# A change to a kernel

A Trainium2 kernel in raw Bass. Each change is traced through the code before it is run; then its result is given, and at the end why.

## The inputs

From the reference program:

~~~python
kernel_name = 'mk_perceiver_d1_seqx_r2_6fbb17'
~~~

The reference program's inputs, by name, type and shape:

~~~text
x: float32 [4, 128, 512]
ctx_1024: float32 [4, 2048, 512]
L0_xattn_w_proj: float32 [512, 512]
L0_xattn_b_proj: float32 [512]
L0_attn_norm_w: float32 [512]
L0_attn_W_in: float32 [512, 192]
L0_attn_b_in: float32 [192]
L0_attn_W_x: float32 [64, 64]
L0_attn_b_x: float32 [64]
L0_attn_W_dt: float32 [64, 64]
L0_attn_b_dt: float32 [64]
L0_attn_W_out: float32 [64, 512]
L0_attn_b_out: float32 [512]
L0_ffn_gate_w: float32 [8, 512]
L0_ffn_gate_bias: float32 [8]
L0_ffn_w1: float32 [8, 512, 512]
L0_ffn_w3: float32 [8, 512, 512]
L0_ffn_w2: float32 [8, 512, 512]
L0_ffn_sw1: float32 [1024, 512]
L0_ffn_sw3: float32 [1024, 512]
L0_ffn_sw2: float32 [512, 1024]
~~~

## The kernel

This version passes the check below. Parts that the changes do not touch are left out, as marked.

~~~python
import concourse.bass as bass
from concourse import mybir
import numpy as np
F32 = mybir.dt.float32
I32 = mybir.dt.int32
F16 = mybir.dt.float16
U32 = mybir.dt.uint32
ALU = mybir.AluOpType
ACT = mybir.ActivationFunctionType
AX = mybir.AxisListType
P = 128
B = 4
D = 512
C = D // P
S = 2048
J = S // P
HD = 32
HG = P // HD
G = B * C
T = B * P
ST = 64
E = 8
K_TOP = 2
HS = J // 2
MB = HG * HG
KS = 3 * HD
KM = KS + 2
SC = float(HD) ** -0.5
EPS = 1e-5
WS = 16.0
NB = K_TOP * T // P + E - 1
NV = NB - E
ROWS = 1
STAGES = ([("shared", 0, it) for it in range(C)] + [("shared", 1, 0)] + [("block", k, 0) for k in range(NB)]
          + [("shared", 1, it) for it in range(1, C)])
FRONT = C + 1
STAGE_OF = {(kind, a, it): n for n, (kind, a, it) in enumerate(STAGES)}
def stage_of_block(k):
    return STAGE_OF["block", k, 0]
def seq_of_block(k):
    return 1 if k == 0 else k + 2
def seq_of_stage(n):
    kind, a, _ = STAGES[n]
    return seq_of_block(a) if kind == "block" else 2 * a
def home_of(q):
    return {0: 0, 1: 1, 2: 2}.get(q, (q - 1) % 2)
def splits_at(n):
    kind, k, it = STAGES[n]
    if kind == "shared":
        return {1: [(1, 0)], 2: [(1, 1), (2, 0)], 3: [(2, 1), (1, 2), (2, 2)], 4: [(3, 0)]}.get(n, [])
    return ([(seq_of_block(k + 1), m) for m in (1, 2) if k < NB - 1]
            + [(seq_of_block(k + 2), 0) for _ in range(1) if k + 2 < NB])
def build_program(nc, t, out):
    sb = nc.alloc_sbuf_tensor
    scoped = []
    def temp(name, shape, dt):
        h = nc.sbuf_tensor(name, shape, dt)
        scoped.append(h)
        return h.__enter__()
# ... lines 60 to 64 left out
    yg = big
    xr = wproj.bitcast(F16)
    wide = wproj.bitcast(F16).rearrange("p n (a z c) -> p n a z c", a=HG, z=2)
    zw, q0 = wide[:, 0:2, :, :, :], wide[:, 2:4, :, :, :]
    win = sb("win", [P, C, 4 * ST], F32)
    normw = sb("normw", [P, C], F32)
    biases = sb("biases", [P, 2, D], F32)
# ... lines 72 to 75 left out
    eps = sb("eps", [P, 2], F32)
# ... lines 77 to 81 left out
    one = sb("one", [P, P], F32)
    trih = sb("trih", [P, 2, P], F16)
    idf = sb("idf", [P, P], F32)
    idh = sb("idh", [P, P], F16)
# ... lines 86 to 94 left out
    r1 = sb("r1", [P, 3, B], F32)
# ... lines 96 to 105 left out
    kt = temp("kt", [P, 2, HG, S // 4], F32)
    kh = temp("kh", [P, 2, HG, S // 4], F16)
    kl = temp("kl", [P, 2, HG, S // 4], F16)
    kstk = temp("kstk", [KM, 2, HG, HG, S // 4], F16)
    third = wst[0:KM, 1, :, :, :].rearrange("p m c n -> p (m c n)").bitcast(F16)[:, 0:HG * S]
    stacks = [kstk[:, 0, :, :, :], kstk[:, 1, :, :, :],
              third.rearrange("p (q a s) -> p q a s", q=HG, a=HG)]
    v = temp("v", [P, 2, J, P], F32)
    pt = temp("pt", [P, 4, 2, HG, P], F32)
# ... lines 115 to 117 left out
    q2 = temp("q2", [KM, 2, HG, P], F16)
# ... lines 119 to 121 left out
    ones = temp("ones", [P, HD], F32)
# ... lines 123 to 152 left out
    xs_rows = nc.dram_tensor("xs_rows", (NB * P, 2 * D), F16, kind="Internal").ap()
    ys_rows = nc.dram_tensor("ys_rows", (NB * P, D), F32, kind="Internal").ap()
    xg, ye = x[:, 0:3, :].bitcast(F16), xn[:, 0:2, :]
    sil = win[:, :, :].rearrange("p (h c) n -> p h (c n)", h=2)
    bank = nc.alloc_psum_tensor("bank", [P, 8, 512], F32)
    def half_bank(n):
        return bank[:, n, :].bitcast(F16)
    sem = nc.alloc_semaphore
    consts = sem("consts_loaded")
    x_in = sem("x_loaded")
    x0_in = sem("x_first_batch_loaded")
    id_in = sem("identity_loaded")
    ones_in = sem("ones_rows_loaded")
    kt_in = [sem("kt_loaded_0"), sem("kt_loaded_1")]
    v_in = [sem("v_loaded_0"), sem("v_loaded_1")]
    k_rep = [[sem(f"k_stacked_{q}_{h}") for h in range(2)] for q in range(3)]
    split_hi = sem("split_hi")
    split_lo = sem("split_lo")
    lo_dve = sem("split_lo_by_vector")
    ones_set = sem("ones_set")
# ... lines 173 to 180 left out
    xs_lo = sem("queries_low")
    wide_hi = sem("wide_queries_high")
    wide_lo = sem("wide_queries_low")
    wq_ready = sem("wide_queries_transposed")
    wq_done = sem("wide_queries_copied")
    qT_ready = sem("queries_transposed")
    q1_done = sem("queries_copied")
    sh_ready = sem("shifted_transposed")
    q2_done = sem("shifted_copied")
    m_ready = sem("max_ring_filled")
    m_taken = sem("max_ring_taken")
    mx_step = sem("max_step")
    st_done = sem("scores_ready")
    exp_done = sem("exp_done")
# ... lines 195 to 229 left out
    one_set = sem("constants_set")
# ... lines 231 to 261 left out
    MAXIMA = (range(4, 8), range(8, 12), range(12, MB), range(0, 4))
    def block_of(k):
        h, k = divmod(k, 2 * HG)
        return k // 2, 2 * h + k % 2
    def queries_of(j):
        q = xn[:, :, :].rearrange("p b (c n) -> p (b c) n", c=C)[:, j, :].rearrange("p (a d) -> p a d", a=HG)
        return q, xs[:, j % 2, :, :]
    def maxima_in(i, p):
        j = i + 1 + p // 3
        return [(j, k) for k in MAXIMA[p] if j < G]
    def scores_in(i, p):
        return [n for n in (HS * i + 2 * p + 2, HS * i + 2 * p + 3) if n < HS * G]
    CONSTS = [(bproj[:, :], "bproj"), (bout[:, :], "bout"), (wproj[:, :, :], "wproj"), (win[:, :, :], "win"),
# ... lines 275 to 278 left out
    def stack_rows(eng, j, h, src, rows):
        for row in rows:
            for q in (2 * h, 2 * h + 1):
                eng.dma_start(stacks[j % 3][row:row + HD, q, :, :],
                              src[q * HD:(q + 1) * HD, j % 2, :, :]).then_inc(k_rep[j % 3][h], 16)
    @blk.sync
    def _(sp):
        def load_k(j):
            if j >= 2:
                sp.wait_ge(lo_dve, 2 if j < 4 else 3)
                if j > 2:
                    sp.wait_ge(split_lo, j - 2)
            sp.dma_start(kt[:, j % 2, :, :], t["keysT"][j]).then_inc(kt_in[j % 2], 16)
        def load_v(j):
            if j >= 2:
                sp.wait_ge(pv_done, HS * (j - 1))
            sp.dma_start(v[:, j % 2, :, :], t["vals"][j]).then_inc(v_in[j % 2], 16)
        def copies(j, h, src, rows):
            stack_rows(sp, j, h, src, rows)
        def stack(j, h):
            sp.wait_ge(split_hi, 2 * j + 2)
            if j >= 3:
                sp.wait_ge(st_done, HS * (j - 3) + HS // 2 * (h + 1))
            copies(j, h, kh, (0, 2 * HD))
            if j > 0:
                sp.wait_ge(split_lo, j)
            if j in (0, 2):
                sp.wait_ge(lo_dve, 2 if j == 0 else 3)
            copies(j, h, kl, (HD,))
        sp.dma_start(x[:, 0, :], t["x"][:, 0, :]).then_inc(x0_in, 16)
        load_k(0)
        sp.dma_start(idh[:, :], t["idh"]).then_inc(id_in, 16)
        load_k(1)
        sp.dma_start(kstk[KS:KM, :, :, :, :].rearrange("k b q a s -> k (b q a s)"),
                     t["ones"].rearrange("k b a s -> k (b a s)")).then_inc(ones_in, 16)
        sp.dma_start(third[KS:KM, :], t["ones"][:, 0, :, :].rearrange("k a s -> k (a s)")).then_inc(ones_in, 16)
        stack(0, 0)
        stack(0, 1)
        load_k(2)
        stack(1, 0)
        load_v(0)
        stack(1, 1)
        load_k(3)
        sp.dma_start(x[:, 1:B, :], t["x"][:, 1:B, :]).then_inc(x_in, 16)
        stack(2, 0)
        load_v(1)
        stack(2, 1)
        load_v(2)
        stack(3, 0)
        load_k(4)
        stack(3, 1)
        for i in range(G):
            if 0 < i < G - 4:
                load_k(i + 4)
            if 1 < i < G - 1:
                load_v(i + 1)
            if i == G - 4:
                for dst, name in CONSTS:
                    sp.dma_start(dst, t[name]).then_inc(consts, 16)
            if i in (G - 3, G - 2):
                for m in ((0,), (1, 2))[i - G + 3]:
                    sp.dma_start(wst[:, 0, m, :, :], t["ffw"][0, m]).then_inc(w_in[0][m], 16)
            if 0 < i < G - 3:
                stack(i + 3, 0)
# ... lines 343 to 349 left out
        def load_w(q, m, expert):
            sp.wait_ge(w_lo[m], q - 1)
            sp.dma_start(wst[:, q % 2, m, :, :], t["ffw"][expert, m]).then_inc(w_in[q % 2][m], 16)
# ... lines 353 to 362 left out
        def expert_of(k):
            return 2 + k if k < E else over[k - E] + 2
# ... lines 365 to 369 left out
        for b in range(B):
            sp.wait_ge(x3_done, b + 1)
            sp.dma_start(out[b], x1[:, b, :]).then_inc(stored, 16)
        sp.wait_ge(stored, 16 * B)
    NC = 16 * len(CONSTS)
    @blk.scalar
    def _(act):
        def split_keys(j, h):
            heads = slice(h * HG // 2, (h + 1) * HG // 2)
            if h == 0:
                act.wait_ge(kt_in[j % 2], 16 * (j // 2 + 1))
                if j >= 2:
                    for half in range(2):
                        act.wait_ge(k_rep[(j - 2) % 3][half], 16 * 6 * ((j - 2) // 3 + 1))
                    if j - 2 < ROWS:
                        act.wait_ge(m_ready, MB * (j - 1))
            act.activation(kh[:, j % 2, heads, :].rearrange("p a s -> p (a s)"),
                           kt[:, j % 2, heads, :].rearrange("p a s -> p (a s)"), ACT.Copy).then_inc(split_hi, 1)
        def root(ready, count, b0, b1):
            act.wait_ge(ready, count)
            act.activation(lnv[:, 0, b0:b1], mv[:, b0:b1, 1], ACT.Sqrt, bias=eps[:, 0:1]).then_inc(roots, 1)
        def wide_high(j):
            q, _ = queries_of(j)
            act.wait_ge(xn_done, 1)
            if j >= 2:
                act.wait_ge(wq_ready, j - 1)
            act.activation(zw[:, j % 2, :, 0, :].rearrange("p a (r d) -> p a r d", r=HG),
                           q.unsqueeze(2).broadcast_to([P, HG, HG, HD]), ACT.Copy).then_inc(wide_hi, 1)
        def take_wide(j):
            if j >= 2:
                act.wait_ge(m_ready, MB * (j - 1))
            act.wait_ge(wq_ready, j + 1)
            for half in range(2):
                act.activation(q0[:, j % 2, 2 * half:2 * half + 2, :, :].rearrange("k a z t -> k (a z t)"),
                               half_bank(6 + (j + 1) % 2)[:, 512 * half:512 * half + 512], ACT.Copy).then_inc(wq_done, 1)
        def take_queries(j):
            if j < ROWS:
                take_wide(j)
                return
            act.wait_ge(qT_ready, j - ROWS + 1)
            if j >= 2:
                act.wait_ge(m_ready, MB * (j - 1))
            act.activation(q1[:, j % 2, :, :], half_bank(6 + (j + 1) % 2)[0:KS, 512:1024]
                           .rearrange("k (a t) -> k a t", a=HG), ACT.Copy).then_inc(q1_done, 1)
        def take_shifted(j):
            act.wait_ge(sh_ready, j + 1)
            if j >= 2:
                act.wait_ge(st_done, HS * (j - 1))
            act.activation(q2[:, j % 2, :, :], half_bank(6 + j % 2)[0:KM, 512:1024]
                           .rearrange("k (a t) -> k a t", a=HG), ACT.Copy).then_inc(q2_done, 1)
        def queries_high(j):
            q, z = queries_of(j)
            act.wait_ge(xn_done, j // C + 1)
            if j >= 2:
                act.wait_ge(sh_ready, j - 1)
            act.activation(z[:, :, 0:2 * HD].rearrange("p a (r d) -> p a r d", r=2),
                           q.unsqueeze(2).broadcast_to([P, HG, 2, HD]), ACT.Copy).then_inc(xs_hi, 1)
        def exponent(n):
            act.wait_ge(st_done, n + 1)
            if n >= 4:
                act.wait_ge(pv_done, n - 3)
                act.wait_ge(add_done, n - 3)
            act.activation(pt[:, n % 4, :, :, :].rearrange("p j a t -> p (j a t)"),
                           bank[:, 2 * (n % 2):2 * (n % 2) + 2, :].rearrange("p j n -> p (j n)"),
                           ACT.Exp, scale=SC).then_inc(exp_done, 1)
        act.wait_ge(eps_set, 2)
        act.activation(r1[:, 0, 0:2], eps[:, :], ACT.Sqrt)
        root(ln1_var, 1, 0, 1)
        wide_high(0)
        for h in range(2):
            split_keys(0, h)
        take_queries(0)
        queries_high(0)
        queries_high(1)
        for h in range(2):
            split_keys(1, h)
        take_queries(1)
        act.activation(r1[:, 1, 0:2], eps[:, :], ACT.Exp)
        take_shifted(0)
        for n in range(2):
            exponent(n)
            split_keys(2, n)
        queries_high(2)
        def split_first(m):
            act.wait_ge(w_in[0][m], 16)
            if m == 0:
                act.wait_ge(split_lo, G - 1)
                for j in (G - 2, G - 1):
                    for half in range(2):
                        act.wait_ge(k_rep[j % 3][half], 16 * 6 * (j // 3 + 1))
            act.activation(ws[:, 0, 0, m, :, :].rearrange("p c n -> p (c n)"),
                           wst[:, 0, m, :, :].rearrange("p c n -> p (c n)"), ACT.Copy, scale=WS).then_inc(w_hi[m], 1)
        for i in range(G):
            for p in range(HS // 2):
# ... lines 464 to 466 left out
                    split_first(0)
                if p == 1 and i + 2 < G:
                    take_queries(i + 2)
                if p in ((2, 3) if i < 3 else (0, 1)) and i + 3 < G:
                    split_keys(i + 3, p % 2)
                if p == 2 and i + 1 < G:
                    take_shifted(i + 1)
# ... lines 474 to 479 left out
        def split_high(q, m):
            act.wait_ge(w_in[q % 2][m], 16 * (q // 2 + 1))
            if q >= 3:
                before = C - 1 if q == 3 else stage_of_block(q - 4)
                act.wait_ge((a_ready, b_ready, down_done)[m], before + 1)
            act.activation(ws[:, home_of(q), 0, m, :, :].rearrange("p c n -> p (c n)"),
                           wst[:, q % 2, m, :, :].rearrange("p c n -> p (c n)"), ACT.Copy, scale=WS)\
                .then_inc(w_hi[m], 1)
        def copy_high(b):
            act.wait_ge(h3T_ready, b + 1)
            act.activation(xh[:, :, b * P:(b + 1) * P], bank[:, b, :].rearrange("p (c n) -> p c n", c=C),
                           ACT.Copy).then_inc(xh_done, 1)
        def copy_normed(b):
            act.wait_ge(hnT_ready, b + 1)
            act.activation(hnT[:, :, b * P:(b + 1) * P], bank[:, 4 + b, :].rearrange("p (c n) -> p c n", c=C),
                           ACT.Copy).then_inc(hnT_act, 1)
# ... lines 496 to 526 left out
        def silu(n):
            act.wait_ge(a_ready, n + 1)
            if n >= 2:
                act.wait_ge(mul_done, n - 1)
            act.activation(sil[:, n % 2, :], bank[:, 6 if n == 1 else 4, :], ACT.Silu, scale=1.0 / WS)\
                .then_inc(sil_done, 1)
        def hidden_high(n):
            act.wait_ge(mul_done, n + 1)
            if n >= 2:
                act.wait_ge(down_done, n - 1)
            act.activation(hh[:, n % 2, :], hf[:, n % 2, :], ACT.Copy).then_inc(h_hi, 1)
        def copy_out(k):
            act.wait_ge(down_done, stage_of_block(k) + 1)
            if k >= 2:
                act.wait_ge(y_st[k % 2], 16 * (k // 2))
            act.activation(ye[:, k % 2, :], bank[:, 7, :], ACT.Copy, scale=1.0 / WS).then_inc(ye_done, 1)
# ... lines 543 to 553 left out
    def _(pool):
        def split_keys(j, a):
            if a % 2 == 0:
                pool.wait_ge(split_hi, 2 * j + a // 2 + 1)
            low = pool.tensor_tensor(kl[:, j % 2, a, :], kt[:, j % 2, a, :], kh[:, j % 2, a, :], ALU.subtract)
            if a == HG - 1:
                low.then_inc(split_lo, 1)
        pool.memset(eps[:, 0:1], EPS).then_inc(eps_set, 1)
        pool.memset(eps[:, 1:2], EPS * 1e-8).then_inc(eps_set, 1)
        pool.memset(ones[:, :], 1.0).then_inc(ones_set, 1)
        pool.memset(one[:, :], 1.0).then_inc(one_set, 1)
        pool.memset(trih[:, 1, :], 1.0).then_inc(one_set, 1)
        def queries_low(j):
            q, z = queries_of(j)
            pool.wait_ge(xs_hi, j + 1)
            pool.tensor_tensor(z[:, :, 2 * HD:KS], q, z[:, :, 0:HD], ALU.subtract).then_inc(xs_lo, 1)
        queries_low(0)
        queries_low(1)
        for a in range(HG):
            split_keys(1, a)
        queries_low(2)
        def pair_sum(n):
            pool.wait_ge(exp_done, n + 1)
            if n >= 4:
                pool.wait_ge(den_done, n - 3)
            pool.tensor_tensor(ps2[:, n % 4, :, :], pt[:, n % 4, 0, :, :], pt[:, n % 4, 1, :, :], ALU.add)\
                .then_inc(add_done, 1)
        def add_bias(b):
            pool.wait_ge(xn_done, B)
            pool.wait_ge(consts, NC)
            pool.tensor_tensor(x[:, b, :], x[:, b, :], bproj[:, :], ALU.add).then_inc(xb_done, 1)
        for i in range(G - 1):
            for hs in range(HS):
                pair_sum(HS * i + hs)
                if i == 0 and hs == 1:
                    for a in (2, 3):
                        split_keys(2, a)
                late = 2 * (i < 3)
                if hs in (3 + late, 5 + late) and i + 3 < G:
                    for a in ((0, 1) if hs == 3 + late else (2, 3)):
                        split_keys(i + 3, a)
# ... lines 595 to 608 left out
        def load_x(k):
            if k >= 3:
                pool.wait_ge(xt_ready, k - 2)
            pool.dma_start(xg[:, k % 3, :], xs_rows[k * P:(k + 1) * P, :]).then_inc(xg_in[k % 3], 16)
        def store_y(k):
            pool.wait_ge(ye_done, k + 1)
            pool.dma_start(ys_rows[k * P:(k + 1) * P, :], ye[:, k % 2, :]).then_inc(y_st[k % 2], 16)
# ... lines 616 to 638 left out
    def _(dve):
        links = [0]
        def link(ins):
            links[0] += 1
            ins.then_inc(chain, 1)
            dve.wait_ge(chain, links[0])
        def stats(src, b, done):
            link(dve.bn_stats(st6[:, b, :], src[:, b, :]))
            dve.bn_aggr(mv[:, b, :], st6[:, b, :]).then_inc(done, 1)
        def take_max(j, k):
            a, q = block_of(k)
            dve.wait_ge(m_ready, MB * j + k + 1)
            dve.tensor_reduce(mx[:, a, q:q + 1], bank[:, 4 + k % 2, :], AX.X, ALU.max).then_inc(m_taken, 1)
        def shift(j):
            dve.wait_ge(m_taken, MB * (j + 1))
            z = xs[:, j % 2, :, :]
            dve.tensor_reduce(z[:, :, KS:KS + 1], mx[:, :, :], AX.X, ALU.max, negate=True).then_inc(mx_step, 1)
            dve.tensor_reduce(negm[:, :, 0:1], mx[:, :, :], AX.X, ALU.max, negate=True).then_inc(mx_step, 1)
            dve.wait_ge(mx_step, 4 * j + 1)
            dve.tensor_reduce(negm[:, :, 1:2], z[:, :, KS:KS + 1], AX.X, ALU.max, negate=True).then_inc(mx_step, 1)
            dve.wait_ge(mx_step, 4 * j + 3)
            with nc.allow_low_precision(reason="the sum of two terms is exact and rounded once"):
                dve.tensor_reduce(z[:, :, KS + 1:KM], negm[:, :, :], AX.X, ALU.add).then_inc(mx_step, 1)
        def invert(i):
            dve.wait_ge(den_done, HS * (i + 1))
            if i > 0:
                dve.wait_ge(o_free, i)
            dve.reciprocal(rden[:, :], bank[:, 6 + i % 2, P:2 * P]).then_inc(o_rd, 1)
        def divide(i):
            dve.wait_ge(o_rd, i + 1)
            dve.tensor_tensor(ao[:, i, :], bank[:, 6 + i % 2, 0:P], rden[:, :], ALU.mult).then_inc(o_free, 1)
        def first_norm(b0, b1):
            for b in range(b0, b1):
                stats(x, b, ln1_var)
        def first_normed(b):
            dve.tensor_scalar(xn[:, b, :], x[:, b, :], mv[:, b, 0:1], lnv[:, 2, b:b + 1], ALU.subtract,
                              ALU.mult).then_inc(xn_done, 1)
        dve.wait_ge(x0_in, 16)
        first_norm(0, 1)
        def low_parts(j, h):
            dve.wait_ge(split_hi, 2 * j + h + 1)
            heads = slice(2 * h, 2 * h + 2)
            dve.tensor_tensor(kl[:, j % 2, heads, :], kt[:, j % 2, heads, :], kh[:, j % 2, heads, :], ALU.subtract)\
                .then_inc(lo_dve, 1)
        dve.wait_ge(roots, 1)
        link(dve.reciprocal(lnv[:, 2, 0:1], lnv[:, 0, 0:1]))
        first_normed(0)
        dve.wait_ge(xn_done, 1)
        dve.wait_ge(wide_hi, 1)
        dve.tensor_tensor(zw[:, 0, :, 1, :].rearrange("p a (r d) -> p a r d", r=HG),
                          queries_of(0)[0].unsqueeze(2).broadcast_to([P, HG, HG, HD]),
                          zw[:, 0, :, 0, :].rearrange("p a (r d) -> p a r d", r=HG), ALU.subtract).then_inc(wide_lo, 1)
        low_parts(0, 0)
        low_parts(0, 1)
        for k in range(0, MB, 2):
            a, q = block_of(k)
            dve.wait_ge(m_ready, k + 2)
            pair = 2 * (k // 2 % 3)
            dve.tensor_reduce(mx[:, a, q:q + 2], bank[:, pair:pair + 2, :], AX.X, ALU.max).then_inc(m_taken, 2)
        shift(0)
        for j, k in maxima_in(-1, 3):
            take_max(j, k)
        def scale_win():
            dve.wait_ge(consts, NC)
            for c in range(C):
                dve.tensor_scalar(win[:, c, :], win[:, c, :], normw[:, c:c + 1], None, ALU.mult)\
                    .then_inc(win_done, 1)
        def split_low(q, m):
            dve.wait_ge(w_hi[m], q + 1)
            dve.scalar_tensor_tensor(ws[:, home_of(q), 1, m, :, :].rearrange("p c n -> p (c n)"),
                                     wst[:, q % 2, m, :, :].rearrange("p c n -> p (c n)"), WS,
                                     ws[:, home_of(q), 0, m, :, :].rearrange("p c n -> p (c n)"),
                                     ALU.mult, ALU.subtract).then_inc(w_lo[m], 1)
        def make_constants():
            dve.wait_ge(one_set, 2)
            dve.tensor_scalar(starts[:, :], iota[:, :], float(P), None, ALU.mult)
            link(dve.tensor_tensor_scan(upper[:, :], one[:, :], idf[:, :], 0.0, ALU.mult, ALU.add))
            dve.tensor_tensor(trih[:, 0, :], upper[:, :], idf[:, :], ALU.subtract).then_inc(tri_done, 1)
            link(dve.tensor_copy(gwh[:, :, 0:E], gwt[:, :, :]))
            dve.tensor_tensor(gwh[:, :, E:2 * E], gwt[:, :, :], gwh[:, :, 0:E], ALU.subtract).then_inc(gw_split, 1)
        def pair_sum(n):
            dve.wait_ge(add_done, n)
            dve.wait_ge(exp_done, n + 1)
            dve.wait_ge(den_done, n - 3)
            dve.tensor_tensor(ps2[:, n % 4, :, :], pt[:, n % 4, 0, :, :], pt[:, n % 4, 1, :, :], ALU.add)\
                .then_inc(add_done, 1)
        for i in range(G):
            for p in range(HS // 2):
# ... lines 727 to 746 left out
                    scale_win()
                if i == G - 1 and p == 1:
                    make_constants()
                if p == 0 and i == 0:
                    low_parts(2, 0)
        invert(G - 1)
        divide(G - 1)
        split_low(0, 0)
# ... lines 755 to 787 left out
        def third_norm(b):
            dve.wait_ge(roots, 11 + b)
            link(dve.reciprocal(lnv[:, 2, b:b + 1], lnv[:, 0, b:b + 1]))
            dve.tensor_scalar(xn[:, b, :], x2[:, b, :], mv[:, b, 0:1], lnv[:, 2, b:b + 1], ALU.subtract,
                              ALU.mult).then_inc(h3_done, 1)
        def split_tokens(b):
            dve.wait_ge(xh_done, b + 1)
            dve.tensor_tensor(xl[:, :, b * P:(b + 1) * P], bank[:, b, :].rearrange("p (c n) -> p c n", c=C),
                              xh[:, :, b * P:(b + 1) * P], ALU.subtract).then_inc(xl_done, 1)
# ... lines 797 to 812 left out
        def over_e(col):
            return r1[:, col, :].unsqueeze(2).broadcast_to([P, B, E])
# ... lines 815 to 835 left out
            def per_token(row):
                return row.unsqueeze(1).broadcast_to([P, B, E])
# ... lines 838 to 864 left out
        def gated(n):
            dve.wait_ge(sil_done, n + 1)
            dve.wait_ge(b_ready, n + 1)
            dve.scalar_tensor_tensor(hf[:, n % 2, :], bank[:, 7 if n == 1 else 5, :], 1.0 / WS, sil[:, n % 2, :],
                                     ALU.mult, ALU.mult).then_inc(mul_done, 1)
        def hidden_low(n):
            dve.wait_ge(h_hi, n + 1)
            dve.tensor_tensor(hl[:, n % 2, :], hf[:, n % 2, :], hh[:, n % 2, :], ALU.subtract).then_inc(h_lo, 1)
        def slots(k):
            dve.wait_ge(xt_ready, k + 1)
            if k >= 2:
                dve.wait_ge(b_ready, stage_of_block(k - 2) + 1)
            dve.tensor_copy(xt[:, k % 2, :, :], half_bank(6).rearrange("p (c n) -> p c n", c=2 * C)).then_inc(xt_done, 1)
        choose_experts()
        def combine(b):
            dve.wait_ge(yg_in[b], 16 * K_TOP)
            link(dve.scalar_tensor_tensor(x2[:, b, :], yg[:, K_TOP * b, :], gk[:, 0, b:b + 1], x2[:, b, :], ALU.mult,
                                          ALU.add))
            link(dve.scalar_tensor_tensor(x2[:, b, :], yg[:, K_TOP * b + 1, :], gk[:, 1, b:b + 1], x2[:, b, :],
                                          ALU.mult, ALU.add))
        def finish(b):
            dve.wait_ge(y_ready, b + 1)
            dve.scalar_tensor_tensor(x1[:, b, :], bank[:, b, :], 1.0 / WS, x2[:, b, :], ALU.mult, ALU.add)\
                .then_inc(x3_done, 1)
# ... lines 889 to 915 left out
        finish(B - 1)
    @blk.tensor
    def _(pe):
        def wide_queries(j):
            pe.wait_ge(wide_lo, j + 1)
            for n in range(2 * HG):
                mm = pe.transpose(half_bank(6 + (j + 1) % 2)[:, n * P:(n + 1) * P], zw[:, j % 2, n // 2, n % 2, :],
                                  idh[:, :])
            mm.then_inc(wq_ready, 1)
        def queries(j):
            if j < ROWS:
                wide_queries(j)
                return
            pe.wait_ge(xs_lo, j + 1)
            if j >= 3:
                pe.wait_ge(o_free, j - 2)
            for a in range(HG):
                mm = pe.transpose(half_bank(6 + (j + 1) % 2)[0:KS, 512 + a * P:512 + (a + 1) * P],
                                  xs[:, j % 2, a, 0:KS], idh[:, :])
            mm.then_inc(qT_ready, 1)
        def max_scores(j, k):
            a, q = block_of(k)
            if k == 0:
                pe.wait_ge(q1_done, j - ROWS + 1)
            if k % (2 * HG) == 0:
                pe.wait_ge(k_rep[j % 3][k // (2 * HG)], 16 * 6 * (j // 3 + 1))
            pe.wait_ge(m_taken, MB * j + k - 1)
            pe.matmul(bank[:, 4 + k % 2, :], q1[:, j % 2, a, :], stacks[j % 3][0:KS, q, a, :],
                      start=True, stop=True).then_inc(m_ready, 1)
        def max_pair(j, k):
            a, q = block_of(k)
            pe.wait_ge(wq_done, 2 * j + a // 2 + 1)
            pe.wait_ge(split_hi, 2 * j + a // 2 + 1)
            if k >= 6:
                pe.wait_ge(m_taken, k - 4)
            home = k % 6
            for n, (z, keys) in enumerate(((0, kh), (1, kh), (0, kl))):
                if n == 2:
                    pe.wait_ge(lo_dve, a // 2 + 1)
                for d in range(2):
                    lanes = slice((q + d) * HD, (q + d + 1) * HD)
                    mm = pe.matmul(bank[:, home + d, :], q0[lanes, j % 2, a, z, :], keys[lanes, j % 2, a, :],
                                   start=(n == 0), stop=(n == 2))
                    if n == 2:
                        mm.then_inc(m_ready, 1)
        def shifted(j):
            pe.wait_ge(mx_step, 4 * j + 4)
            if j < ROWS:
                pe.wait_ge(xs_lo, j + 1)
            following = min(j + 1, G - 1)
            if following < ROWS:
                pe.wait_ge(wq_done, 2 * following + 2)
            else:
                pe.wait_ge(q1_done, following - ROWS + 1)
            for a in range(HG):
                mm = pe.transpose(half_bank(6 + j % 2)[0:KM, 512 + a * P:512 + (a + 1) * P], xs[:, j % 2, a, :],
                                  idh[:, :])
            mm.then_inc(sh_ready, 1)
        def scores(n):
            i, hs = divmod(n, HS)
            if hs == 0:
                pe.wait_ge(q2_done, i + 1)
            if i < ROWS and hs % (HS // 2) == 0:
                pe.wait_ge(k_rep[i % 3][hs // (HS // 2)], 16 * 6 * (i // 3 + 1))
            if n >= 2:
                pe.wait_ge(exp_done, n - 1)
            for j in range(2):
                tile = 2 * hs + j
                for a in range(HG):
                    mm = pe.matmul(bank[:, 2 * (n % 2) + j, a * P:(a + 1) * P],
                                   stacks[i % 3][:, tile // 4, a, tile % 4 * P:(tile % 4 + 1) * P], q2[:, i % 2, a, :],
                                   start=True, stop=True)
            mm.then_inc(st_done, 1)
        def values(n):
            i, hs = divmod(n, HS)
            pe.wait_ge(exp_done, n + 1)
            if hs == 0:
                pe.wait_ge(v_in[i % 2], 16 * (i // 2 + 1))
                if i >= 2:
                    pe.wait_ge(o_free, i - 1)
            for j in range(2):
                tile = 2 * hs + j
                for a in range(HG):
                    mm = pe.matmul(bank[a * HD:(a + 1) * HD, 6 + i % 2, 0:P], v[:, i % 2, tile, a * HD:(a + 1) * HD],
                                   pt[:, n % 4, j, a, :], start=(tile == 0), stop=(tile == J - 1),
                                   skip_group_check=True)
            mm.then_inc(pv_done, 1)
        def denominators(n):
            i, hs = divmod(n, HS)
            pe.wait_ge(add_done, n + 1)
            for a in range(HG):
                mm = pe.matmul(bank[a * HD:(a + 1) * HD, 6 + i % 2, P:2 * P], ones[:, :], ps2[:, n % 4, a, :],
                               start=False, stop=(hs == HS - 1), skip_group_check=True)
            mm.then_inc(den_done, 1)
        pe.wait_ge(ones_set, 1)
        pe.wait_ge(id_in, 16)
        def keep_busy(count):
            for _ in range(count):
                pe.matmul(bank[:, 7, 0:P], one[:, :], one[:, :], start=True, stop=True)
        pe.wait_ge(one_set, 1)
        keep_busy(20)
        queries(0)
        for k in range(0, MB, 2):
            max_pair(0, k)
        queries(1)
        keep_busy(6)
        shifted(0)
        def first_products(i, p):
            tenants = maxima_in(i, p)
            for a, n in enumerate(scores_in(i, p)):
                for j, k in tenants[a:a + 1]:
                    max_scores(j, k)
                if p == 1 and a == 1 and i + 2 < G:
                    queries(i + 2)
                scores(n)
            for j, k in tenants[2:]:
                max_scores(j, k)
        def second_products(i, p):
            done = [HS * i + 2 * p, HS * i + 2 * p + 1]
            for n in (done[0] - 2, done[1] - 2):
                if n >= 0:
                    denominators(n)
            for n in done:
                values(n)
# ... lines 1040 to 1062 left out
        def project(b):
            pe.wait_ge(o_free, C * (b + 1))
            for c in range(C):
                mm = pe.matmul(bank[:, b, :], ao[:, C * b + c, :], wproj[:, c, :], start=(c == 0), stop=(c == C - 1))
            mm.then_inc(proj_done, 1)
        def transpose_normed(b):
            pe.wait_ge(hn_done, b + 1)
            for c in range(C):
                mm = pe.transpose(bank[:, 4 + b, c * P:(c + 1) * P], hn[:, b, c * P:(c + 1) * P], idf[:, :])
            mm.then_inc(hnT_ready, 1)
        def scan_in(b0, b1, n, columns, ready):
            pe.wait_ge(hnT_act, b1)
            part = slice(b0 * P, b1 * P)
            for c in range(C):
                mm = pe.matmul(bank[:, n, part], win[:, c, columns], hnT[:, c, part], start=(c == 0),
                               stop=(c == C - 1))
            mm.then_inc(ready, 1)
        UZ, GG = slice(0, 2 * ST), slice(2 * ST, 4 * ST)
# ... lines 1081 to 1133 left out
        def transpose_slots(k):
            pe.wait_ge(xg_in[k % 3], 16 * (k // 3 + 1))
            pe.wait_ge(xt_done, k) if k else pe.wait_ge(mul_done, 2)
            for c in range(2 * C):
                mm = pe.transpose(half_bank(6)[:, c * P:(c + 1) * P], xg[:, k % 3, c * P:(c + 1) * P], idh[:, :])
            mm.then_inc(xt_ready, 1)
        def transpose_tokens(b):
            pe.wait_ge(h3_done, b + 1)
            for c in range(C):
                mm = pe.transpose(bank[:, b, c * P:(c + 1) * P], xn[:, b, c * P:(c + 1) * P], idf[:, :])
            mm.then_inc(h3T_ready, 1)
        FIRST, SECOND = slice(0, T // 2), slice(T // 2, T)
# ... lines 1146 to 1228 left out
def kernel(**inputs):
# ... lines 1230 to 1233 left out
    def rows(w):
        w = w.reshape(*w.shape[:-2], w.shape[-2] // P, P, w.shape[-1])
        return np.moveaxis(w, -2, -3)
    def spread(row):
        return np.broadcast_to(row, (P, *row.shape))
# ... lines 1239 to 1244 left out
    for n, part in enumerate((a["attn_b_in"][P:], a["attn_b_x"], a["attn_b_dt"])):
# ... lines 1246 to 1270 left out
    for name, arr in arrays.items():
        arr = np.ascontiguousarray(arr)
        feed[f"in_{name}"] = arr
        aps[name] = nc.dram_tensor(f"in_{name}", arr.shape, mybir.dt.from_np(arr.dtype), kind="ExternalInput").ap()
    out = nc.dram_tensor("out_0", (B, P, D), F32, kind="ExternalOutput").ap()
# ... lines 1276 to 1279 left out
~~~

## The check

Each version is built for the chip and then run in the instruction-level simulator with its race detector on. The run must end, and the outputs must be finite and agree with the reference within bounds. A version can fail by a data race, a semaphore race, a deadlock, NaN or inf, wrong values, a read of memory that it has not written, or a refusal by the build. The simulator fills memory that was never written with NaN and refuses most reads of bytes that still belong to an earlier tile.

## Change 1, to the kernel above

~~~diff
--- before.py
+++ after.py
@@ -30,7 +30,6 @@
 WS = 16.0
 NB = K_TOP * T // P + E - 1
 NV = NB - E
-ROWS = 1
 STAGES = ([("shared", 0, it) for it in range(C)] + [("shared", 1, 0)] + [("block", k, 0) for k in range(NB)]
           + [("shared", 1, it) for it in range(1, C)])
 FRONT = C + 1
@@ -65,7 +64,7 @@
     yg = big
     xr = wproj.bitcast(F16)
     wide = wproj.bitcast(F16).rearrange("p n (a z c) -> p n a z c", a=HG, z=2)
-    zw, q0 = wide[:, 0:2, :, :, :], wide[:, 2:4, :, :, :]
+    zw, q0, q2w = wide[:, 0, :, :, :], wide[:, 1, :, :, :], wide[:, 2, :, 0, :]
     win = sb("win", [P, C, 4 * ST], F32)
     normw = sb("normw", [P, C], F32)
     biases = sb("biases", [P, 2, D], F32)
@@ -106,9 +105,10 @@
     kt = temp("kt", [P, 2, HG, S // 4], F32)
     kh = temp("kh", [P, 2, HG, S // 4], F16)
     kl = temp("kl", [P, 2, HG, S // 4], F16)
-    kstk = temp("kstk", [KM, 2, HG, HG, S // 4], F16)
+    kstk = temp("kstk", [P, 2, HG, HG, S // 4], F16)
     third = wst[0:KM, 1, :, :, :].rearrange("p m c n -> p (m c n)").bitcast(F16)[:, 0:HG * S]
-    stacks = [kstk[:, 0, :, :, :], kstk[:, 1, :, :, :],
+    kh0, kl0 = kstk[:, 0, 0, :, :], kstk[:, 0, 1, :, :]
+    stacks = [kstk[0:KM, 0, :, :, :], kstk[0:KM, 1, :, :, :],
               third.rearrange("p (q a s) -> p q a s", q=HG, a=HG)]
     v = temp("v", [P, 2, J, P], F32)
     pt = temp("pt", [P, 4, 2, HG, P], F32)
@@ -181,6 +181,7 @@
     xs_lo = sem("queries_low")
     wide_hi = sem("wide_queries_high")
     wide_lo = sem("wide_queries_low")
+    shift_spread = sem("first_shift_spread")
     wq_ready = sem("wide_queries_transposed")
     wq_done = sem("wide_queries_copied")
     qT_ready = sem("queries_transposed")
@@ -266,6 +267,10 @@
     def queries_of(j):
         q = xn[:, :, :].rearrange("p b (c n) -> p (b c) n", c=C)[:, j, :].rearrange("p (a d) -> p a d", a=HG)
         return q, xs[:, j % 2, :, :]
+    def copied(j):
+        return 16 * 6 * (j // 3 + (j % 3 > 0))
+    def tile_of(i, hs, j):
+        return 2 * hs + j if i else C * (2 * (hs % 2) + j) + hs // 2
     def maxima_in(i, p):
         j = i + 1 + p // 3
         return [(j, k) for k in MAXIMA[p] if j < G]
@@ -285,9 +290,7 @@
     def _(sp):
         def load_k(j):
             if j >= 2:
-                sp.wait_ge(lo_dve, 2 if j < 4 else 3)
-                if j > 2:
-                    sp.wait_ge(split_lo, j - 2)
+                sp.wait_ge(split_lo, j - 2) if j > 2 else sp.wait_ge(lo_dve, 2)
             sp.dma_start(kt[:, j % 2, :, :], t["keysT"][j]).then_inc(kt_in[j % 2], 16)
         def load_v(j):
             if j >= 2:
@@ -298,35 +301,32 @@
         def stack(j, h):
             sp.wait_ge(split_hi, 2 * j + 2)
             if j >= 3:
-                sp.wait_ge(st_done, HS * (j - 3) + HS // 2 * (h + 1))
+                sp.wait_ge(st_done, HS * (j - 3) + HS // 2 * (h + 1 if j > 3 else 2))
             copies(j, h, kh, (0, 2 * HD))
-            if j > 0:
-                sp.wait_ge(split_lo, j)
-            if j in (0, 2):
-                sp.wait_ge(lo_dve, 2 if j == 0 else 3)
+            sp.wait_ge(split_lo, j)
             copies(j, h, kl, (HD,))
         sp.dma_start(x[:, 0, :], t["x"][:, 0, :]).then_inc(x0_in, 16)
         load_k(0)
         sp.dma_start(idh[:, :], t["idh"]).then_inc(id_in, 16)
+        def ones_rows(stack):
+            sp.dma_start(stack, t["ones"][:, 0, :, :].rearrange("k a s -> k (a s)")).then_inc(ones_in, 16)
         load_k(1)
-        sp.dma_start(kstk[KS:KM, :, :, :, :].rearrange("k b q a s -> k (b q a s)"),
-                     t["ones"].rearrange("k b a s -> k (b a s)")).then_inc(ones_in, 16)
-        sp.dma_start(third[KS:KM, :], t["ones"][:, 0, :, :].rearrange("k a s -> k (a s)")).then_inc(ones_in, 16)
-        stack(0, 0)
-        stack(0, 1)
+        ones_rows(stacks[1][KS:KM, :, :, :].rearrange("k q a s -> k (q a s)"))
+        ones_rows(third[KS:KM, :])
         load_k(2)
         stack(1, 0)
         load_v(0)
         stack(1, 1)
         load_k(3)
-        sp.dma_start(x[:, 1:B, :], t["x"][:, 1:B, :]).then_inc(x_in, 16)
         stack(2, 0)
         load_v(1)
         stack(2, 1)
+        sp.dma_start(x[:, 1:B, :], t["x"][:, 1:B, :]).then_inc(x_in, 16)
+        load_k(4)
         load_v(2)
         stack(3, 0)
-        load_k(4)
         stack(3, 1)
+        ones_rows(stacks[0][KS:KM, :, :, :].rearrange("k q a s -> k (q a s)"))
         for i in range(G):
             if 0 < i < G - 4:
                 load_k(i + 4)
@@ -378,41 +378,36 @@
             heads = slice(h * HG // 2, (h + 1) * HG // 2)
             if h == 0:
                 act.wait_ge(kt_in[j % 2], 16 * (j // 2 + 1))
-                if j >= 2:
+                if j >= 3:
                     for half in range(2):
-                        act.wait_ge(k_rep[(j - 2) % 3][half], 16 * 6 * ((j - 2) // 3 + 1))
-                    if j - 2 < ROWS:
-                        act.wait_ge(m_ready, MB * (j - 1))
-            act.activation(kh[:, j % 2, heads, :].rearrange("p a s -> p (a s)"),
+                        act.wait_ge(k_rep[(j - 2) % 3][half], copied(j - 2))
+            keys = kh[:, j % 2, heads, :] if j else kh0[:, heads, :]
+            act.activation(keys.rearrange("p a s -> p (a s)"),
                            kt[:, j % 2, heads, :].rearrange("p a s -> p (a s)"), ACT.Copy).then_inc(split_hi, 1)
         def root(ready, count, b0, b1):
             act.wait_ge(ready, count)
             act.activation(lnv[:, 0, b0:b1], mv[:, b0:b1, 1], ACT.Sqrt, bias=eps[:, 0:1]).then_inc(roots, 1)
-        def wide_high(j):
-            q, _ = queries_of(j)
+        def wide_high():
             act.wait_ge(xn_done, 1)
-            if j >= 2:
-                act.wait_ge(wq_ready, j - 1)
-            act.activation(zw[:, j % 2, :, 0, :].rearrange("p a (r d) -> p a r d", r=HG),
-                           q.unsqueeze(2).broadcast_to([P, HG, HG, HD]), ACT.Copy).then_inc(wide_hi, 1)
-        def take_wide(j):
-            if j >= 2:
-                act.wait_ge(m_ready, MB * (j - 1))
-            act.wait_ge(wq_ready, j + 1)
+            act.activation(zw[:, :, 0, :].rearrange("p a (r d) -> p a r d", r=HG),
+                           queries_of(0)[0].unsqueeze(2).broadcast_to([P, HG, HG, HD]), ACT.Copy).then_inc(wide_hi, 1)
+        def take_wide():
+            act.wait_ge(wq_ready, 1)
             for half in range(2):
-                act.activation(q0[:, j % 2, 2 * half:2 * half + 2, :, :].rearrange("k a z t -> k (a z t)"),
-                               half_bank(6 + (j + 1) % 2)[:, 512 * half:512 * half + 512], ACT.Copy).then_inc(wq_done, 1)
+                act.activation(q0[:, 2 * half:2 * half + 2, :, :].rearrange("k a z t -> k (a z t)"),
+                               half_bank(7)[:, 512 * half:512 * half + 512], ACT.Copy).then_inc(wq_done, 1)
         def take_queries(j):
-            if j < ROWS:
-                take_wide(j)
-                return
-            act.wait_ge(qT_ready, j - ROWS + 1)
+            act.wait_ge(qT_ready, j)
             if j >= 2:
                 act.wait_ge(m_ready, MB * (j - 1))
             act.activation(q1[:, j % 2, :, :], half_bank(6 + (j + 1) % 2)[0:KS, 512:1024]
                            .rearrange("k (a t) -> k a t", a=HG), ACT.Copy).then_inc(q1_done, 1)
         def take_shifted(j):
             act.wait_ge(sh_ready, j + 1)
+            if j == 0:
+                act.activation(q2w, half_bank(6)[:, 512:1024].rearrange("k (a t) -> k a t", a=HG), ACT.Copy)\
+                    .then_inc(q2_done, 1)
+                return
             if j >= 2:
                 act.wait_ge(st_done, HS * (j - 1))
             act.activation(q2[:, j % 2, :, :], half_bank(6 + j % 2)[0:KM, 512:1024]
@@ -435,20 +430,21 @@
         act.wait_ge(eps_set, 2)
         act.activation(r1[:, 0, 0:2], eps[:, :], ACT.Sqrt)
         root(ln1_var, 1, 0, 1)
-        wide_high(0)
+        wide_high()
         for h in range(2):
             split_keys(0, h)
-        take_queries(0)
+        take_wide()
         queries_high(0)
         queries_high(1)
         for h in range(2):
             split_keys(1, h)
+        for h in range(2):
+            split_keys(2, h)
+        act.activation(r1[:, 1, 0:2], eps[:, :], ACT.Exp)
         take_queries(1)
-        act.activation(r1[:, 1, 0:2], eps[:, :], ACT.Exp)
         take_shifted(0)
-        for n in range(2):
-            exponent(n)
-            split_keys(2, n)
+        exponent(0)
+        exponent(1)
         queries_high(2)
         def split_first(m):
             act.wait_ge(w_in[0][m], 16)
@@ -456,7 +452,7 @@
                 act.wait_ge(split_lo, G - 1)
                 for j in (G - 2, G - 1):
                     for half in range(2):
-                        act.wait_ge(k_rep[j % 3][half], 16 * 6 * (j // 3 + 1))
+                        act.wait_ge(k_rep[j % 3][half], copied(j))
             act.activation(ws[:, 0, 0, m, :, :].rearrange("p c n -> p (c n)"),
                            wst[:, 0, m, :, :].rearrange("p c n -> p (c n)"), ACT.Copy, scale=WS).then_inc(w_hi[m], 1)
         for i in range(G):
@@ -467,7 +463,7 @@
                     split_first(0)
                 if p == 1 and i + 2 < G:
                     take_queries(i + 2)
-                if p in ((2, 3) if i < 3 else (0, 1)) and i + 3 < G:
+                if p in ((2, 3) if i < 2 else (0, 1)) and i + 3 < G:
                     split_keys(i + 3, p % 2)
                 if p == 2 and i + 1 < G:
                     take_shifted(i + 1)
@@ -569,8 +565,9 @@
             pool.tensor_tensor(z[:, :, 2 * HD:KS], q, z[:, :, 0:HD], ALU.subtract).then_inc(xs_lo, 1)
         queries_low(0)
         queries_low(1)
-        for a in range(HG):
-            split_keys(1, a)
+        for j in (1, 2):
+            for a in range(HG):
+                split_keys(j, a)
         queries_low(2)
         def pair_sum(n):
             pool.wait_ge(exp_done, n + 1)
@@ -585,10 +582,7 @@
         for i in range(G - 1):
             for hs in range(HS):
                 pair_sum(HS * i + hs)
-                if i == 0 and hs == 1:
-                    for a in (2, 3):
-                        split_keys(2, a)
-                late = 2 * (i < 3)
+                late = 2 * (i < 2)
                 if hs in (3 + late, 5 + late) and i + 3 < G:
                     for a in ((0, 1) if hs == 3 + late else (2, 3)):
                         split_keys(i + 3, a)
@@ -675,27 +669,28 @@
                               ALU.mult).then_inc(xn_done, 1)
         dve.wait_ge(x0_in, 16)
         first_norm(0, 1)
-        def low_parts(j, h):
-            dve.wait_ge(split_hi, 2 * j + h + 1)
-            heads = slice(2 * h, 2 * h + 2)
-            dve.tensor_tensor(kl[:, j % 2, heads, :], kt[:, j % 2, heads, :], kh[:, j % 2, heads, :], ALU.subtract)\
-                .then_inc(lo_dve, 1)
         dve.wait_ge(roots, 1)
         link(dve.reciprocal(lnv[:, 2, 0:1], lnv[:, 0, 0:1]))
         first_normed(0)
         dve.wait_ge(xn_done, 1)
         dve.wait_ge(wide_hi, 1)
-        dve.tensor_tensor(zw[:, 0, :, 1, :].rearrange("p a (r d) -> p a r d", r=HG),
+        dve.tensor_tensor(zw[:, :, 1, :].rearrange("p a (r d) -> p a r d", r=HG),
                           queries_of(0)[0].unsqueeze(2).broadcast_to([P, HG, HG, HD]),
-                          zw[:, 0, :, 0, :].rearrange("p a (r d) -> p a r d", r=HG), ALU.subtract).then_inc(wide_lo, 1)
-        low_parts(0, 0)
-        low_parts(0, 1)
+                          zw[:, :, 0, :].rearrange("p a (r d) -> p a r d", r=HG), ALU.subtract).then_inc(wide_lo, 1)
+        for h in range(2):
+            heads = slice(2 * h, 2 * h + 2)
+            dve.wait_ge(split_hi, h + 1)
+            dve.tensor_tensor(kl0[:, heads, :], kt[:, 0, heads, :], kh0[:, heads, :], ALU.subtract).then_inc(lo_dve, 1)
         for k in range(0, MB, 2):
             a, q = block_of(k)
             dve.wait_ge(m_ready, k + 2)
             pair = 2 * (k // 2 % 3)
             dve.tensor_reduce(mx[:, a, q:q + 2], bank[:, pair:pair + 2, :], AX.X, ALU.max).then_inc(m_taken, 2)
         shift(0)
+        dve.wait_ge(mx_step, 4)
+        dve.wait_ge(wq_ready, 1)
+        dve.tensor_copy(zw[:, :, 0, :].rearrange("p a (r d) -> p a r d", r=HG)[:, :, :, 0:2],
+                        queries_of(0)[1][:, :, KS:KM].unsqueeze(2).broadcast_to([P, HG, HG, 2])).then_inc(shift_spread, 1)
         for j, k in maxima_in(-1, 3):
             take_max(j, k)
         def scale_win():
@@ -747,8 +742,6 @@
                     scale_win()
                 if i == G - 1 and p == 1:
                     make_constants()
-                if p == 0 and i == 0:
-                    low_parts(2, 0)
         invert(G - 1)
         divide(G - 1)
         split_low(0, 0)
@@ -916,16 +909,7 @@
         finish(B - 1)
     @blk.tensor
     def _(pe):
-        def wide_queries(j):
-            pe.wait_ge(wide_lo, j + 1)
-            for n in range(2 * HG):
-                mm = pe.transpose(half_bank(6 + (j + 1) % 2)[:, n * P:(n + 1) * P], zw[:, j % 2, n // 2, n % 2, :],
-                                  idh[:, :])
-            mm.then_inc(wq_ready, 1)
         def queries(j):
-            if j < ROWS:
-                wide_queries(j)
-                return
             pe.wait_ge(xs_lo, j + 1)
             if j >= 3:
                 pe.wait_ge(o_free, j - 2)
@@ -936,47 +920,74 @@
         def max_scores(j, k):
             a, q = block_of(k)
             if k == 0:
-                pe.wait_ge(q1_done, j - ROWS + 1)
+                pe.wait_ge(q1_done, j)
             if k % (2 * HG) == 0:
-                pe.wait_ge(k_rep[j % 3][k // (2 * HG)], 16 * 6 * (j // 3 + 1))
+                pe.wait_ge(k_rep[j % 3][k // (2 * HG)], copied(j))
             pe.wait_ge(m_taken, MB * j + k - 1)
             pe.matmul(bank[:, 4 + k % 2, :], q1[:, j % 2, a, :], stacks[j % 3][0:KS, q, a, :],
                       start=True, stop=True).then_inc(m_ready, 1)
-        def max_pair(j, k):
+        def wide_queries():
+            pe.wait_ge(wide_lo, 1)
+            for n in range(2 * HG):
+                mm = pe.transpose(half_bank(7)[:, n * P:(n + 1) * P], zw[:, n // 2, n % 2, :], idh[:, :])
+            mm.then_inc(wq_ready, 1)
+        def first_maxima(k):
             a, q = block_of(k)
-            pe.wait_ge(wq_done, 2 * j + a // 2 + 1)
-            pe.wait_ge(split_hi, 2 * j + a // 2 + 1)
+            pe.wait_ge(wq_done, a // 2 + 1)
+            pe.wait_ge(split_hi, a // 2 + 1)
             if k >= 6:
                 pe.wait_ge(m_taken, k - 4)
-            home = k % 6
-            for n, (z, keys) in enumerate(((0, kh), (1, kh), (0, kl))):
+            for n, (z, keys) in enumerate(((0, kh0), (1, kh0), (0, kl0))):
                 if n == 2:
                     pe.wait_ge(lo_dve, a // 2 + 1)
                 for d in range(2):
                     lanes = slice((q + d) * HD, (q + d + 1) * HD)
-                    mm = pe.matmul(bank[:, home + d, :], q0[lanes, j % 2, a, z, :], keys[lanes, j % 2, a, :],
+                    mm = pe.matmul(bank[:, k % 6 + d, :], q0[lanes, a, z, :], keys[lanes, a, :],
                                    start=(n == 0), stop=(n == 2))
                     if n == 2:
                         mm.then_inc(m_ready, 1)
+        def first_scores(n):
+            if n == 0:
+                pe.wait_ge(q2_done, 1)
+                pe.wait_ge(one_set, 2)
+            if n >= 2:
+                pe.wait_ge(exp_done, n - 1)
+            part = slice(n // 2 * P, (n // 2 + 1) * P)
+            for a in range(HG):
+                for m, (z, keys) in enumerate(((0, kh0), (0, kl0), (1, kh0))):
+                    for j in range(2):
+                        q = 2 * (n % 2) + j
+                        lanes = slice(q * HD, (q + 1) * HD)
+                        pe.matmul(bank[:, 2 * (n % 2) + j, a * P:(a + 1) * P], keys[lanes, a, part],
+                                  q0[lanes, a, z, :], start=(m == 0), stop=False)
+                for j in range(2):
+                    q = 2 * (n % 2) + j
+                    lanes = slice(q * HD, q * HD + 2)
+                    mm = pe.matmul(bank[:, q, a * P:(a + 1) * P], trih[lanes, 1, :], q2w[lanes, a, :], start=False,
+                                   stop=True)
+            mm.then_inc(st_done, 1)
+        def first_shifted():
+            pe.wait_ge(shift_spread, 1)
+            pe.wait_ge(q1_done, 1)
+            for a in range(HG):
+                mm = pe.transpose(half_bank(6)[:, 512 + a * P:512 + (a + 1) * P], zw[:, a, 0, :], idh[:, :])
+            mm.then_inc(sh_ready, 1)
         def shifted(j):
             pe.wait_ge(mx_step, 4 * j + 4)
-            if j < ROWS:
-                pe.wait_ge(xs_lo, j + 1)
-            following = min(j + 1, G - 1)
-            if following < ROWS:
-                pe.wait_ge(wq_done, 2 * following + 2)
-            else:
-                pe.wait_ge(q1_done, following - ROWS + 1)
+            pe.wait_ge(q1_done, min(j + 1, G - 1))
             for a in range(HG):
                 mm = pe.transpose(half_bank(6 + j % 2)[0:KM, 512 + a * P:512 + (a + 1) * P], xs[:, j % 2, a, :],
                                   idh[:, :])
             mm.then_inc(sh_ready, 1)
         def scores(n):
             i, hs = divmod(n, HS)
+            if i == 0:
+                first_scores(n)
+                return
             if hs == 0:
                 pe.wait_ge(q2_done, i + 1)
-            if i < ROWS and hs % (HS // 2) == 0:
-                pe.wait_ge(k_rep[i % 3][hs // (HS // 2)], 16 * 6 * (i // 3 + 1))
+            if n == 3 * HS:
+                pe.wait_ge(ones_in, 48)
             if n >= 2:
                 pe.wait_ge(exp_done, n - 1)
             for j in range(2):
@@ -994,7 +1005,7 @@
                 if i >= 2:
                     pe.wait_ge(o_free, i - 1)
             for j in range(2):
-                tile = 2 * hs + j
+                tile = tile_of(i, hs, j)
                 for a in range(HG):
                     mm = pe.matmul(bank[a * HD:(a + 1) * HD, 6 + i % 2, 0:P], v[:, i % 2, tile, a * HD:(a + 1) * HD],
                                    pt[:, n % 4, j, a, :], start=(tile == 0), stop=(tile == J - 1),
@@ -1007,19 +1018,19 @@
                 mm = pe.matmul(bank[a * HD:(a + 1) * HD, 6 + i % 2, P:2 * P], ones[:, :], ps2[:, n % 4, a, :],
                                start=False, stop=(hs == HS - 1), skip_group_check=True)
             mm.then_inc(den_done, 1)
-        pe.wait_ge(ones_set, 1)
-        pe.wait_ge(id_in, 16)
         def keep_busy(count):
             for _ in range(count):
                 pe.matmul(bank[:, 7, 0:P], one[:, :], one[:, :], start=True, stop=True)
         pe.wait_ge(one_set, 1)
         keep_busy(20)
-        queries(0)
+        pe.wait_ge(ones_set, 1)
+        pe.wait_ge(id_in, 16)
+        wide_queries()
         for k in range(0, MB, 2):
-            max_pair(0, k)
+            first_maxima(k)
         queries(1)
         keep_busy(6)
-        shifted(0)
+        first_shifted()
         def first_products(i, p):
             tenants = maxima_in(i, p)
             for a, n in enumerate(scores_in(i, p)):
~~~

### Trace

1. Hunks in order.
 - `ROWS` goes. `zw`, `q0`, `q2w` become `wide[:, 0]`, `wide[:, 1]`, `wide[:, 2, :, 0]` on `wproj`.
 - `kstk` goes from 98 to 128 partitions; `kh0`, `kl0` are its slot 0, groups 0 and 1.
 - New: semaphore `shift_spread`, helpers `copied` and `tile_of`.
 - SP: `load_k` and `stack` waits change, `stack(0, *)` goes, the ones rows become three DMAs, `load_k(4)` and `x[:, 1:B]` move.
 - ACT: `split_keys(0)` writes `kh0`; `split_keys(2)` comes earlier; `take_shifted(0)` fills `q2w`.
 - Pool: key set 2 is split at start-up; `late` covers i < 2.
 - DVE: `kl0` is written, and a new copy spreads the shift into `zw`.
 - PE: `first_scores` and `first_shifted` are new; `values` uses `tile_of`; n = 24 waits on `ones_in` 48.

2. Shapes. `wide` is [P, 4, 4, 2, 128] in fp16. `wide[:, 1]` is contiguous in (a z t), so the rearrange of `q0` holds. `wide_queries` transposes `zw[:, n // 2, n % 2, :]` into column n*128, the same (a z) order. `kstk[:, 0, 0]` is [128, 4, 512], equal to one `kt` slot. The wider `kstk` adds no bytes per partition.

3. Is the first scores' arithmetic right? Lanes q*32..q*32+31 of `kh0` hold sequence quarter q, as `stack_rows` takes `src[q * HD:(q + 1) * HD]`. Per group a, `((0, kh0), (0, kl0), (1, kh0))` gives hi·hi, hi·lo and lo·hi. Then `trih[lanes, 1, :]`, ones on two lanes, multiplies `q2w[lanes]`. After the transpose of `zw[:, a, 0, :]`, partition r*32+d holds column (r, d), and the new DVE copy puts the two shift parts at d = 0 and 1 of each r. Other d hold finite old queries and are not read. The sum matches the 98-row product.

4. Are tiles paired with the right values? n = 0 handles q = 0, 1 with part 0: tiles 0 and 4. `tile_of(0, 0, j)` = 4*j. n = 1: q = 2, 3, tiles 8 and 12. n = 3: tiles 9, 13. n = 7: tiles 11, 15. Tile 0 is first and tile 15 last, so `start=(tile == 0)` and `stop=(tile == J - 1)` still bound the group.

5. PSUM flags in `first_scores`. Bank 2*(n%2)+j equals q. Groups a = 0..3 in one bank are opened and stopped one after another; the two j groups open together are in different banks. The Trainium skill's PSUM page says a `first_mm` clears bits of the whole bank, not data, so finished groups survive. It also forbids different row tiles in one bank at once: here bank q is always fed from row tile 32q. `first_maxima` left banks 0..5 from other lanes, but `q2_done` follows `shift_spread`, which follows all `m_taken`. n = 2 waits `exp_done` 1.

6. New operands before first read. `trih[:, 1, :]`: `pe.wait_ge(one_set, 2)`. `q2w`: `q2_done` 1. `kl0`: PE waited `lo_dve` 1 and 2 in `first_maxima`. `idh`: `id_in` 16 still precedes `wide_queries`. `keep_busy(20)` reads only `one`, guarded by `one_set` 1.

7. Spread copy. It waits `mx_step` 4, which completes both shift columns, and `wq_ready` 1, after which PE has read `zw`. `first_shifted` waits `shift_spread`. It writes bank 6 at fp16 columns 512..1023, where `queries(1)` also wrote; `pe.wait_ge(q1_done, 1)` means ACT has taken those. `take_shifted(0)` reads all 128 partitions, all written by the transposes.

8. The removed `xs_lo` wait in `shifted(0)`: can `queries_high(2)` overwrite `xs[:, 0]` while Pool reads it in `queries_low(0)`? `queries_high(2)` waits `sh_ready` 1; that follows `q1_done` 1, then `qT_ready` 1, then `queries(1)`, which waited `xs_lo` 2. The chain survives by that route.

9. Key buffers. `kh[:, 0]` and `kl[:, 0]` are first used for j = 2, so no old copies exist and `if j >= 3` is enough. `kt[:, 0]` is reloaded for j = 2 after `lo_dve` 2; DVE had waited `split_hi`. For j = 3, 4, 5 the wait is `split_lo` 1, 2, 3, one per Pool set from j = 1, matching. Pool's reads of `kh` follow `split_hi` 2j + a//2 + 1. `split_keys(3)` waits `k_rep[1]` 96 = 6 DMAs of 16; `copied(3)` = 96, `copied(4)` = 192, `copied(6)` = 192, right now that j = 0 has no copies.

10. Slot 0 reuse. `stack(3, h)` overwrites `kh0` and `kl0` rows. Both halves wait `st_done` 8, the last of the first scores. The first matmuls issued earlier complete earlier, as the TensorE page has MATMULs complete in program order. The later `ones_rows(stacks[0]...)` sits behind the same wait and overwrites partitions 96 and 97, after their last read.

11. `ones_in`. Two early DMAs make 32, the third 48. The n = 24 wait covers stack 0's first use by full scores. What covers n = 8 on stack 1? No printed line waits for 32; the old version read ones rows at n = 0 with two DMAs, so its wait must lie in the unprinted, unchanged PE lines. Such a wait before scores(0) cannot be met by the third DMA, which needs `st_done` 8.

12. Deadlock at start. SP: `load_k(2)` needs `lo_dve` 2, from DVE after `split_hi` 2, independent of PE. ACT then does sets 1 and 2 before `take_queries(1)`; set 2 needs only `load_k(2)`. Pool splits 1 and 2, giving `split_lo` 2, so stacks 1 and 2, `load_k(3)` and `load_k(4)` proceed. `load_v(2)` waits `pv_done` 8. Within i = 0 PE needs stacks 1 and 2, already issued, and v(0). Pool's `queries_low(2)` waits `xs_hi` 3, which comes after `exponent(1)`; PE needs `xs_lo` 3 only at i = 0, p = 1. No cycle.

13. Middle and last trips. i = 2 now splits set 5 at p = 0, 1; `load_k(5)` is issued at SP's i = 1 and `k_rep[0]` 96 comes from `stack(3)`, which needs `split_lo` 3, made by Pool at i = 0, hs = 7. SP then reaches `stack(4)` with `st_done` 12 and 16. Set 15 at i = 12 follows the unchanged pattern; `split_first` waits `copied(14)` = 480 and `copied(15)` = 480, matching five uses of slots 2 and 0.

14. `wproj` is reloaded at i = G - 4, far after SP passed `st_done` 8, so `zw`, `q0` and `q2w` are dead. The x load only moves and keeps no new wait that depends on batch 1.

15. Forecast: no fault found. The riskiest new access is the overwrite of `kh0`/`kl0` by `stack(3, h)` and the ones rows, closed by `sp.wait_ge(st_done, HS * (j - 3) + HS // 2 * (h + 1 if j > 3 else 2))`. What is left is the unprinted 32 wait on `ones_in`. The version should pass.

Verdict before the run: it passes the check (chance of passing: 86 in 100).

### Result

The version passed the check. It also gave the right result on a Trainium2 chip.

## Why change 1 passed

A near version failed with a data race:

~~~text
PsumBankConflict: PSUM bank conflict (core 0): PE WRITE(bank) and the earlier PE WRITE(bank) both use PSUM bank 0, partitions 0-31, and nothing orders them: the earlier instruction is PE instruction #95 and engine PE is only synchronized with PE instructions through #90. PSUM collision: two Tensor Engine matmuls from different row tiles (stationary operands at SBUF partitions 0 and 96, tiling mode 32x128) write the same PSUM bank quadrant (partitions 0-127 and 0-127) without ordering. The PE array runs different row tiles of one tiling mode concurrently; on trn2 this is NRT error 1004 (PSUM_COLLISION) at 4 or more fp32 columns per matmul and silently wrong sums at 1-2 columns.
[cut]
~~~

From that version to this one (the hunks that bear on the fault; 3 others are left out):

~~~diff
--- before.py
+++ after.py
@@ -65,5 +65,5 @@
     xr = wproj.bitcast(F16)
     wide = wproj.bitcast(F16).rearrange("p n (a z c) -> p n a z c", a=HG, z=2)
-    zw, q0 = wide[:, 0, :, :, :], wide[:, 1, :, :, :]
+    zw, q0, q2w = wide[:, 0, :, :, :], wide[:, 1, :, :, :], wide[:, 2, :, 0, :]
     win = sb("win", [P, C, 4 * ST], F32)
     normw = sb("normw", [P, C], F32)
@@ -404,4 +405,8 @@
         def take_shifted(j):
             act.wait_ge(sh_ready, j + 1)
+            if j == 0:
+                act.activation(q2w, half_bank(6)[:, 512:1024].rearrange("k (a t) -> k a t", a=HG), ACT.Copy)\
+                    .then_inc(q2_done, 1)
+                return
             if j >= 2:
                 act.wait_ge(st_done, HS * (j - 1))
@@ -683,4 +688,8 @@
             dve.tensor_reduce(mx[:, a, q:q + 2], bank[:, pair:pair + 2, :], AX.X, ALU.max).then_inc(m_taken, 2)
         shift(0)
+        dve.wait_ge(mx_step, 4)
+        dve.wait_ge(wq_ready, 1)
+        dve.tensor_copy(zw[:, :, 0, :].rearrange("p a (r d) -> p a r d", r=HG)[:, :, :, 0:2],
+                        queries_of(0)[1][:, :, KS:KM].unsqueeze(2).broadcast_to([P, HG, HG, 2])).then_inc(shift_spread, 1)
         for j, k in maxima_in(-1, 3):
             take_max(j, k)
@@ -952,11 +962,17 @@
                                   q0[lanes, a, z, :], start=(m == 0), stop=False)
                 for j in range(2):
-                    mm = pe.matmul(bank[:, 2 * (n % 2) + j, a * P:(a + 1) * P], stacks[1][KS:KM, 0, 0, 0:P],
-                                   q2[KS:KM, 0, a, :], start=False, stop=True)
+                    q = 2 * (n % 2) + j
+                    lanes = slice(q * HD, q * HD + 2)
+                    mm = pe.matmul(bank[:, q, a * P:(a + 1) * P], trih[lanes, 1, :], q2w[lanes, a, :], start=False,
+                                   stop=True)
             mm.then_inc(st_done, 1)
+        def first_shifted():
+            pe.wait_ge(shift_spread, 1)
+            pe.wait_ge(q1_done, 1)
+            for a in range(HG):
+                mm = pe.transpose(half_bank(6)[:, 512 + a * P:512 + (a + 1) * P], zw[:, a, 0, :], idh[:, :])
+            mm.then_inc(sh_ready, 1)
         def shifted(j):
             pe.wait_ge(mx_step, 4 * j + 4)
-            if j == 0:
-                pe.wait_ge(xs_lo, 1)
             pe.wait_ge(q1_done, min(j + 1, G - 1))
             for a in range(HG):
~~~

The easiest place to break was the shift term added to the first scores. PE accumulates it into the bank where the key products have just gone, and those products use stationary lanes q*32 to q*32+31.

The near version fed the shift from `stacks[1][KS:KM, 0, 0, 0:P]` and `q2[KS:KM, 0, a, :]`. KS is 96, so this was row tile 96 in every bank. For q = 0, bank 0 then took writes from row tiles 0 and 96 with nothing ordering them. The message names exactly these: bank 0, stationary partitions 0 and 96, both writers on PE.

In the passing version `lanes = slice(q * HD, q * HD + 2)` starts at 32q, the same row tile as the key products. Within `first_scores`, row tiles 0, 32, 64 and 96 each write only their own bank 0 to 3. The two shift parts reach those lanes through the DVE copy into `zw[:, :, 0, :]`, `first_shifted` and `q2w`; the stationary ones come from `trih[lanes, 1, :]`.

The deciding rule is on the PSUM page of the Trainium skill and in the message: different row tiles of one tiling mode may not write one bank × quadrant at once. The page adds that software must order them.

The trace in hindsight. Step 5 decided it: "bank q is always fed from row tile 32q", with the rule that "forbids different row tiles in one bank at once". That is the exact fault of the near version. No step misjudges the outcome, but step 10 is loose: only `stack(3, 0)` writes groups 0 and 1, where `kh0` and `kl0` lie, while `stack(3, 1)` writes groups 2 and 3.

Step 11 rests on left-out lines: the wait on `ones_in` for stack 1 "must lie in the unprinted, unchanged PE lines". No printed line shows it. The pass settles that the simulator found nothing unordered there. It does not show which line orders it.

To carry over. When a matmul with a short contraction is added to an accumulation in a PSUM bank, compare the start partition of its stationary operand with those of the other matmuls writing that bank × quadrant; different row tiles of one tiling mode need ordering, even on PE alone.
